# A change to a kernel

A Trainium2 kernel in Tile for eight cores. Each change is traced through the code before it is run; then its result is given, and at the end why.

## The reference

~~~python
import numpy as np
import jax
import jax.numpy as jnp
def _softmax(x, axis=-1):
    return jax.nn.softmax(x, axis=axis)
def _gelu(x):
    return jax.nn.gelu(x, approximate=True)
def _silu(x):
    return jax.nn.silu(x)
def _sigmoid(x):
    return jax.nn.sigmoid(x)
def _layernorm(x, axis=-1, eps=1e-05):
    m = jnp.mean(x, axis=axis, keepdims=True)
    v = jnp.var(x, axis=axis, keepdims=True)
    return (x - m) / jnp.sqrt(v + eps)
def _scatter_add(tgt, idx, src, axis=0):
    return tgt.at[idx].add(src)
def _segment_sum(src, seg, n):
    return jax.ops.segment_sum(src, seg, n)
kernel_name = 'mk_seq_postln_d1_jaxref_r8_d1ba2f'
def setup_float32(seed: int=0):
    np.random.seed(seed)
    _w = jnp.asarray
    def _L0_attn_setup():
        import jax, jax.numpy as jnp
        import numpy as np
        HIDDEN = 512
        NUM_HEADS = 32
        HEAD_DIM = HIDDEN // NUM_HEADS
        def _fp8_roundtrip(x):
            return x.astype(jnp.float8_e4m3fn).astype(jnp.float32)
        key = jax.random.key(0)
        ks = jax.random.split(key, 10)
        B, S = (2, 512)
        hidden_states = jax.random.normal(ks[0], (B, S, HIDDEN), dtype=jnp.float32)
        scale = 0.02
        def lin(kw, kb):
            w = jax.random.normal(kw, (HIDDEN, HIDDEN), dtype=jnp.float32) * scale
            b = jax.random.normal(kb, (HIDDEN,), dtype=jnp.float32) * scale
            return (w, b)
        wq, bq = lin(ks[1], ks[2])
        wk, bk = lin(ks[3], ks[4])
        wv, bv = lin(ks[5], ks[6])
        wl, bl = lin(ks[7], ks[8])
        wq, bq = (_fp8_roundtrip(wq), _fp8_roundtrip(bq))
        wk, bk = (_fp8_roundtrip(wk), _fp8_roundtrip(bk))
        wv, bv = (_fp8_roundtrip(wv), _fp8_roundtrip(bv))
        return {'hidden_states': hidden_states, 'wq': wq, 'bq': bq, 'wk': wk, 'bk': bk, 'wv': wv, 'bv': bv, 'wl': wl, 'bl': bl}
    _L0_attn_in = _L0_attn_setup()
    def _L0_ffn_setup():
        import jax, jax.numpy as jnp
        import numpy as np
        import math
        B, S, IN, OUT = (4, 256, 512, 512)
        E, R, K = (8, 64, 128)
        SCALE = 64.0 / 64.0
        MULTIPLIER = 1.0
        key = jax.random.key(0)
        ks = jax.random.split(key, 6)
        return {'x': jax.random.normal(ks[0], (B, S, IN), jnp.float32), 'W_org': jax.random.normal(ks[1], (OUT, IN), jnp.float32) * 0.02, 'lora_down': jax.random.normal(ks[2], (E, IN, R), jnp.float32) * 0.02, 'lora_up': jax.random.normal(ks[3], (E, R, OUT), jnp.float32) * 0.02, 'lora_keys': jax.random.normal(ks[4], (E, K), jnp.float32), 'Wq': jax.random.normal(ks[5], (K, IN), jnp.float32) * 0.02}
    _L0_ffn_in = _L0_ffn_setup()
    _d = {'L0_attn_hidden_states': _L0_attn_in['hidden_states'], 'L0_attn_wq': _L0_attn_in['wq'], 'L0_attn_bq': _L0_attn_in['bq'], 'L0_attn_wk': _L0_attn_in['wk'], 'L0_attn_bk': _L0_attn_in['bk'], 'L0_attn_wv': _L0_attn_in['wv'], 'L0_attn_bv': _L0_attn_in['bv'], 'L0_attn_wl': _L0_attn_in['wl'], 'L0_attn_bl': _L0_attn_in['bl'], 'L0_ffn_W_org': _L0_ffn_in['W_org'], 'L0_ffn_lora_down': _L0_ffn_in['lora_down'], 'L0_ffn_lora_up': _L0_ffn_in['lora_up'], 'L0_ffn_lora_keys': _L0_ffn_in['lora_keys'], 'L0_ffn_Wq': _L0_ffn_in['Wq']}
    _x0 = _d['L0_attn_hidden_states']
    _d['L0_attn_hidden_states'] = jax.random.normal(jax.random.fold_in(jax.random.key(0), 1), (4, 256, 512), dtype=_x0.dtype)
    del _x0
    return _d
def reference_float32(L0_attn_hidden_states, L0_attn_wq, L0_attn_bq, L0_attn_wk, L0_attn_bk, L0_attn_wv, L0_attn_bv, L0_attn_wl, L0_attn_bl, L0_ffn_W_org, L0_ffn_lora_down, L0_ffn_lora_up, L0_ffn_lora_keys, L0_ffn_Wq):
    def _L0_attn_ref(hidden_states, wq, bq, wk, bk, wv, bv, wl, bl):
        import jax, jax.numpy as jnp
        import numpy as np
        HIDDEN = 512
        NUM_HEADS = 32
        HEAD_DIM = HIDDEN // NUM_HEADS
        def _fp8_roundtrip(x):
            return x.astype(jnp.float8_e4m3fn).astype(jnp.float32)
        B, S, E = hidden_states.shape
        H, D = (NUM_HEADS, HEAD_DIM)
        q = (hidden_states @ wq.T + bq).reshape(B, S, H, D)
        k = (hidden_states @ wk.T + bk).reshape(B, S, H, D)
        v = (hidden_states @ wv.T + bv).reshape(B, S, H, D)
        latent = hidden_states @ wl.T + bl
        scores = jnp.einsum('bshd,bstd->bsht', q, k) / np.sqrt(D).astype(np.float32)
        probs = jax.nn.softmax(scores, axis=-1)
        context = jnp.einsum('bsht,bstd->bshd', probs, v).reshape(B, S, E)
        return context
    def _L0_ffn_ref(x, W_org, lora_down, lora_up, lora_keys, Wq):
        import jax, jax.numpy as jnp
        import numpy as np
        import math
        B, S, IN, OUT = (4, 256, 512, 512)
        E, R, K = (8, 64, 128)
        SCALE = 64.0 / 64.0
        MULTIPLIER = 1.0
        base = jnp.einsum('bsi,oi->bso', x, W_org)
        q = jnp.einsum('bi,ki->bk', x.mean(axis=1), Wq)
        scores = jnp.einsum('bk,ek->be', q, lora_keys) / math.sqrt(K)
        coeffs = jax.nn.softmax(scores, axis=-1)
        h = jnp.einsum('bsi,eir->bser', x, lora_down)
        delta = jnp.einsum('be,bser,ero->bso', coeffs, h, lora_up)
        return base + delta * (SCALE * MULTIPLIER)
    x = L0_attn_hidden_states
    x = _layernorm(x + _L0_attn_ref(x, L0_attn_wq, L0_attn_bq, L0_attn_wk, L0_attn_bk, L0_attn_wv, L0_attn_bv, L0_attn_wl, L0_attn_bl), axis=-1)
    x = _layernorm(x + _L0_ffn_ref(x, L0_ffn_W_org, L0_ffn_lora_down, L0_ffn_lora_up, L0_ffn_lora_keys, L0_ffn_Wq), axis=-1)
    return x
_drawn_inputs = setup_float32
def setup_float32(seed=0):
    import zlib
    import numpy as np
    out = dict(_drawn_inputs(seed))
    spreads = {}
    factors = {'L0_attn_wq': 3.133,
     'L0_attn_bq': 8.0,
     'L0_attn_wk': 2.825,
     'L0_attn_bk': 8.0,
     'L0_attn_bv': 8.0,
     'L0_ffn_lora_keys': 8.0,
     'L0_ffn_Wq': 8.0}
    for name, (base, spread) in spreads.items():
        noise = np.random.default_rng([zlib.crc32(name.encode()), seed]).standard_normal(out[name].shape)
        drawn = base * np.exp(spread * noise) if base else spread * noise
        out[name] = jnp.asarray(drawn.astype(out[name].dtype))
    for name, factor in factors.items():
        out[name] = (out[name] * factor).astype(out[name].dtype)
    return out
def setup_inputs():
    return {k: jnp.asarray(v).astype(jnp.bfloat16) for k, v in setup_float32(0).items()}
def reference(**inputs):
    out = reference_float32(**{k: v.astype(jnp.float32) for k, v in inputs.items()})
    return jax.tree.map(lambda v: v.astype(jnp.bfloat16), out)
~~~

## The kernel

This version passes the check below.

~~~python
from contextlib import ExitStack
import concourse.bass as bass
import concourse.tile as tile
from concourse import mybir
from concourse.libnrt import get_dma_mask_from_physical, logical_to_physical_core_id
from concourse.masks import make_identity
BF = mybir.dt.bfloat16
F32 = mybir.dt.float32
ACT = mybir.ActivationFunctionType
ALU = mybir.AluOpType
AX = mybir.AxisListType
ET = mybir.EngineType
MESH = ("core_a", "core_b")
EPS = 1e-5
def input_shard_spec():
    return {"L0_attn_hidden_states": (MESH, "hbm", None)}
def _route(arm, rank):
    node = arm.logical - arm.logical % 8 + rank
    phys = logical_to_physical_core_id(node)
    return phys % 8, arm.pa.rid, get_dma_mask_from_physical(arm.pa.phys, phys)
def kernel(tc: tile.TileContext, ins: dict, outs: list) -> None:
    nc = tc.nc
    x_d = ins["L0_attn_hidden_states"][:].flatten_outer_dims()
    w_d = [ins["L0_attn_w" + c][:].rearrange("(p c) i -> p c i", c=4) for c in "qkv"]
    wo_d = ins["L0_ffn_W_org"][:]
    down_d = ins["L0_ffn_lora_down"][:]
    up_d = ins["L0_ffn_lora_up"][:]
    keys_d = ins["L0_ffn_lora_keys"][:]
    fq_d = ins["L0_ffn_Wq"][:]
    out_d = outs[0][:].flatten_outer_dims()
    with tc.sbuf_pool(name="sb", bufs=1) as sb, tc.psum_pool(name="ps", bufs=1) as psp:
        keep = [psp.tile([128, 512], F32, name="bank%d" % b) for b in range(4)]
        early = tc.psum_pool(name="early", bufs=1)
        pool = early.__enter__()
        bank = [pool.tile([128, 512], F32, name="early%d" % b) for b in range(4)] + keep
        half = [b[:].bitcast(BF) for b in bank]
        recv = sb.tile([128, 8], F32, name="recv")
        gath = [sb.tile([128, 512], BF, name="gath%d" % r) for r in range(8)]
        mine = sb.tile([128, 512], BF, name="mine")
        coll = tc.collective(
            replica_groups=[list(range(8))],
            shared_outs=[recv[:]] + [g[:] for g in gath[1:]],
            sems=8,
        )
        order = tc.manual_schedule(engines={ET.PE, ET.Activation, ET.DVE, ET.SP})
        with order, ExitStack() as stack:
            x = sb.tile([128, 512], BF, name="x")
            w = [sb.tile([128, 4, 512], BF, name="w%d" % j) for j in range(3)]
            wz = sb.tile([128, 512], BF, name="wz")
            nc.vector.memset(wz[:], 0.0)
            bias = [sb.tile([128, 512], BF, name="bias%d" % j) for j in range(3)]
            for j in range(3):
                nc.vector.memset(bias[j][:], 0.0)
            ones = sb.tile([128, 128], BF, name="ones")
            nc.vector.memset(ones[:], 1.0)
            ident = sb.tile([128, 128], BF, name="ident")
            make_identity(nc, ident[:])
            nc.sync.dma_start(out=x[:], in_=x_d)
            for j, (c, queue) in enumerate(zip("qkv", (nc.sync, nc.sync, nc.gpsimd))):
                queue.dma_start(out=bias[j][0:1, :], in_=ins["L0_attn_b" + c][:].unsqueeze(0))
            fq = sb.tile([128, 512], BF, name="fq")
            keys = sb.tile([8, 128], BF, name="keys")
            wo = sb.tile([128, 4, 512], BF, name="wo")
            down = sb.tile([128, 8, 4, 64], BF, name="down")
            up = sb.tile([128, 4, 512], BF, name="up")
            for j in range(1, 3):
                for hf in range(2):
                    nc.sync.dma_start(
                        out=w[j][:, hf * 2 : hf * 2 + 2], in_=w_d[j][:, hf * 2 : hf * 2 + 2]
                    )
            nc.sync.dma_start(out=wo[:], in_=wo_d.rearrange("(c p) i -> p c i", p=128))
            nc.sync.dma_start(out=fq[:], in_=fq_d)
            nc.sync.dma_start(out=keys[:], in_=keys_d)
            nc.sync.dma_start(
                out=down[:].rearrange("p e c r -> p e (c r)"),
                in_=down_d.rearrange("e (p c) r -> p e (c r)", c=4),
            )
            nc.sync.dma_start(
                out=up[:],
                in_=up_d.rearrange("e r o -> (e r) o").rearrange("(c p) o -> p c o", p=128),
            )
            eps = sb.tile([128, 1], F32, name="eps")
            nc.vector.memset(eps[:], EPS)
            V = sb.tile([128, 32, 17], BF, name="V")
            nc.vector.memset(V[:, :, 16:17], 1.0)
            pmask = sb.tile([128, 2], F32, name="pmask")
            nc.vector.tensor_reduce(
                out=pmask[:],
                in_=ident[:].rearrange("p (a par d) -> p par a d", par=2, d=16),
                axis=AX.XY,
                op=ALU.add,
            )
            cc = stack.enter_context(coll)
            sem_x, sem_g = cc.sems[0], cc.sems
            for hf in range(2):
                nc.scalar.dma_start(
                    out=w[0][:, hf * 2 : hf * 2 + 2], in_=w_d[0][:, hf * 2 : hf * 2 + 2]
                )
            nc.scalar.preload_act_table_set("natural_log_exp_and_others")
            def vcopy(out, in_):
                nc.vector.tensor_copy(out=out, in_=in_)
            def acopy(out, in_):
                nc.scalar.copy(out=out, in_=in_)
            def busy(b, n):
                for _ in range(n):
                    nc.tensor.matmul(
                        bank[b][:], lhsT=wz[:, 0:128], rhs=wz[:], start=True, stop=True
                    )
            PS = {(0, 0): 4, (0, 1): 5, (1, 0): 6, (1, 1): 7, (2, 0): 0, (2, 1): 1}
            TB = {(0, 0): 0, (0, 1): 2, (1, 0): 0, (1, 1): 2, (2, 0): 0, (2, 1): 2}
            ps = {
                key: bank[b][:, 0:256].rearrange("p (c n) -> p c n", c=2) for key, b in PS.items()
            }
            def bias_mm(j, hf, start):
                nc.tensor.matmul(
                    ps[j, hf],
                    lhsT=ident[:, 0:1].to_broadcast([128, 128]),
                    rhs=bias[j][:].rearrange("p (q c) -> p c q", c=4)[:, hf * 2 : hf * 2 + 2],
                    start=start,
                    stop=not start,
                )
            busy(7, 3)
            xT = sb.tile([128, 4, 128], BF, name="xT")
            xTj = sb.tile([128, 4, 128], BF, name="xTj")
            hx = [half[b][:, 0:512].rearrange("p (c n) -> p c n", c=4) for b in range(8)]
            idj = ident[:].rearrange("p (tb j r) -> p j tb r", tb=4, j=4)
            for ic in range(4):
                nc.tensor.transpose(
                    hx[ic // 2][:, ic % 2, :], x[:, ic * 128 : (ic + 1) * 128], ident[:]
                )
            for ic in range(4):
                nc.tensor.transpose(hx[2][:, ic, :], x[:, ic * 128 : (ic + 1) * 128], idj)
            vcopy(xT[:, 0:2], hx[0][:, 0:2])
            acopy(xT[:, 2:4], hx[1][:, 0:2])
            vcopy(xTj[:], hx[2])
            wT = {}
            def trans_w(j, hf):
                for ic in range(4):
                    hb = half[TB[j, hf] + ic // 2].rearrange("p (i k m) -> p i k m", i=4, k=2)
                    for k in range(2):
                        nc.tensor.transpose(
                            hb[:, ic % 2, k, :],
                            w[j][:, hf * 2 + k, ic * 128 : (ic + 1) * 128],
                            ident[:],
                        )
                wT[j, hf] = sb.tile([128, 4, 2, 128], BF, name="wT%d%d" % (j, hf))
            def evac_w(j, hf, part):
                b = TB[j, hf] + part
                (vcopy, acopy)[part](
                    wT[j, hf][:, part * 2 : part * 2 + 2].rearrange("p i k m -> p (i k m)"),
                    half[b][:, 0:512],
                )
            hd = [sb.tile([128, 32, 16], BF, name="hd%d" % j) for j in range(2)]
            tm = {}
            def proj_mm(j, hf, first=False, last=True, ics=range(4)):
                for ic in ics:
                    nc.tensor.matmul(
                        ps[j, hf],
                        lhsT=(xTj if j == 2 else xT)[:, ic, :],
                        rhs=wT[j, hf][:, ic],
                        start=first and ic == 0,
                        stop=last and ic == 3,
                    )
            def proj_tm(j, hf, eng):
                tm[j, hf] = sb.tile([128, 2, 128], BF, name="tm%d%d" % (j, hf))
                eng(tm[j, hf][:], ps[j, hf])
            def proj_hd(j, hf):
                if j < 2:
                    out = hd[j][:, :, hf * 8 : hf * 8 + 8].rearrange("p t (c q) -> p c q t", c=2)
                else:
                    out = V[:, :, 0:16].rearrange("p t (q c) -> p c q t", c=4)
                    out = out[:, hf * 2 : hf * 2 + 2]
                nc.vector.transpose(out=out, in_=tm[j, hf][:].rearrange("p c (h q) -> p c q h", q=4))
            def dT(j, jj, b, k):
                nc.tensor.transpose(
                    hx[b][:, k, :],
                    hd[j][:, jj * 8 : jj * 8 + 8, :].rearrange("p t d -> p (t d)"),
                    ident[:],
                )
            trans_w(0, 0)
            evac_w(0, 0, 0)
            evac_w(0, 0, 1)
            trans_w(0, 1)
            evac_w(0, 1, 0)
            evac_w(0, 1, 1)
            trans_w(1, 0)
            evac_w(1, 0, 0)
            evac_w(1, 0, 1)
            bias_mm(0, 0, True)
            proj_mm(0, 0)
            proj_tm(0, 0, acopy)
            trans_w(1, 1)
            evac_w(1, 1, 0)
            evac_w(1, 1, 1)
            proj_hd(0, 0)
            bias_mm(0, 1, True)
            proj_mm(0, 1)
            proj_tm(0, 1, acopy)
            proj_hd(0, 1)
            bias_mm(1, 0, True)
            proj_mm(1, 0)
            proj_tm(1, 0, acopy)
            proj_hd(1, 0)
            bias_mm(1, 1, True)
            proj_mm(1, 1)
            proj_tm(1, 1, acopy)
            proj_hd(1, 1)
            qs = sb.tile([128, 4, 128], BF, name="qs")
            for jj in range(4):
                dT(0, jj, 4, jj)
            acopy(qs[:], hx[4])
            trans_w(2, 0)
            evac_w(2, 0, 0)
            for jj in range(4):
                dT(1, jj, 5 + jj // 3, jj % 3)
            trans_w(2, 1)
            ks = sb.tile([128, 4, 4, 2, 32], BF, name="ks")
            for e in range(2):
                nc.vector.tensor_scalar(
                    out=ks[:, 0:3, :, e, :],
                    in0=hx[5][:, 0:3].rearrange("p j (tb t) -> p j tb t", tb=4),
                    scalar1=pmask[:, e : e + 1],
                    scalar2=None,
                    op0=ALU.mult,
                )
                nc.scalar.activation(
                    ks[:, 3:4, :, e, :],
                    hx[6][:, 0:1].rearrange("p j (tb t) -> p j tb t", tb=4),
                    ACT.Copy,
                    scale=pmask[:, e : e + 1],
                )
            evac_w(2, 1, 0)
            evac_w(2, 0, 1)
            evac_w(2, 1, 1)
            S = [bank[4 + rg] for rg in range(4)]
            for rg in range(4):
                for j in range(4):
                    for tb in range(4):
                        nc.tensor.matmul(
                            S[rg][tb * 32 : tb * 32 + 32, 0:256].rearrange(
                                "p (e j t) -> p j e t", e=2, j=4
                            )[:, j],
                            lhsT=qs[rg * 32 : rg * 32 + 32, j, tb * 32 : tb * 32 + 32],
                            rhs=ks[rg * 32 : rg * 32 + 32, j, tb],
                            start=j == 0,
                            stop=False,
                            skip_group_check=True,
                        )
            nm = sb.tile([128, 4, 8], BF, name="nm")
            P = [sb.tile([128, 2, 128], BF, name="P%d" % rg) for rg in range(4)]
            PT = sb.tile([128, 4, 2, 128], BF, name="PT")
            def neg_max(rg):
                nc.vector.tensor_reduce(
                    out=nm[:, rg, :],
                    in_=S[rg][:, 0:256].rearrange("p (s t) -> p s t", t=32),
                    axis=AX.X,
                    op=ALU.max,
                    negate=True,
                )
            def sub_max(rg, act=True):
                nc.tensor.matmul(
                    S[rg][:, 0:256],
                    lhsT=ident[:],
                    rhs=nm[:, rg, :].unsqueeze(2).to_broadcast([128, 8, 32]),
                    start=False,
                    stop=True,
                    skip_group_check=True,
                )
                if act:
                    exp_p(rg)
            def exp_p(rg):
                nc.scalar.activation(
                    P[rg][:].rearrange("p b m -> p (b m)"), S[rg][:, 0:256], ACT.Exp, scale=0.25
                )
            def trans_p(rg):
                for e in range(2):
                    nc.tensor.transpose(hx[4 + rg][:, e, :], P[rg][:, e, :], ident[:])
            proj_mm(2, 0, first=True, last=False)
            bias_mm(2, 0, False)
            keysT = sb.tile([128, 2, 2, 4], BF, name="keysT")
            kps = bank[2][:, 0:16]
            for k in range(4):
                nc.tensor.matmul(
                    kps[:, k * 4 : k * 4 + 4],
                    lhsT=keys[:],
                    rhs=ident[0:8, (k // 2 + k) % 2 : 8 : 2],
                    start=True,
                    stop=True,
                )
            nc.scalar.activation(
                keysT[:].rearrange("p k m c -> p (k m c)"), kps, ACT.Copy,
                scale=128.0**-0.5 / 256.0,
            )
            proj_tm(2, 0, acopy)
            gps = bank[2][:, 64:128].rearrange("p (c e) -> p c e", c=4)
            gT = sb.tile([128, 4, 16], BF, name="gT")
            proj_mm(2, 1, first=True, last=False, ics=(0, 1))
            for c in range(4):
                nc.tensor.matmul(
                    gps[:, c, :],
                    lhsT=fq[:, c::4],
                    rhs=keysT[:].rearrange("p k m c -> p (k m c)"),
                    start=True,
                    stop=True,
                )
            acopy(gT[:], gps)
            neg_max(0)
            sub_max(0)
            neg_max(1)
            proj_mm(2, 1, first=False, last=False, ics=(2, 3))
            sub_max(1)
            bias_mm(2, 1, False)
            proj_tm(2, 1, acopy)
            for rg in range(2, 4):
                neg_max(rg)
                sub_max(rg)
                trans_p(rg - 2)
            proj_hd(2, 0)
            vcopy(PT[:, 0], hx[4][:, 0:2])
            proj_hd(2, 1)
            acopy(PT[:, 1], hx[5][:, 0:2])
            trans_p(2)
            vcopy(PT[:, 2], hx[6][:, 0:2])
            trans_p(3)
            acopy(PT[:, 3], hx[7][:, 0:2])
            early.__exit__(None, None, None)
            xv = x[:].rearrange("p (h d) -> p h d", d=16)
            dh = [slice(0, 8), slice(8, 16)]
            Y = [keep[2 + hf][:, 0:256].rearrange("p (h d) -> p h d", d=8) for hf in range(2)]
            def trans_wo(c, b):
                for oc in range(4):
                    nc.tensor.transpose(hx[b][:, oc, :], wo[:, oc, c::4], ident[:])
            def evac_wo(c, b):
                acopy(woT[:, c], half[b][:, 0:512])
            with tc.psum_pool(name="mid", bufs=1) as mid:
                O = mid.tile([128, 4, 512], F32, name="O")
                for rg in range(4):
                    for e in range(2):
                        for tb in range(4):
                            for j in range(4):
                                a = rg * 2 + e
                                nc.tensor.matmul(
                                    O[tb * 32 : tb * 32 + 32, j, a * 17 : a * 17 + 17],
                                    lhsT=PT[j * 32 : j * 32 + 32, rg, e, tb * 32 : tb * 32 + 32],
                                    rhs=V[j * 32 : j * 32 + 32, tb * 8 + a, :],
                                    start=True,
                                    stop=True,
                                )
                for hf in range(2):
                    nc.tensor.matmul(
                        Y[hf], lhsT=ident[:], rhs=xv[:, :, dh[hf]], start=True, stop=False
                    )
                woT = sb.tile([128, 4, 512], BF, name="woT")
                for c in range(2):
                    trans_wo(c, 4 + c)
                    evac_wo(c, 4 + c)
                rinv = sb.tile([128, 4, 8], F32, name="rinv")
                C = sb.tile([128, 4, 8, 16], BF, name="C")
                Ov = O[:, :, 0:136].rearrange("p j (a d) -> p j a d", d=17)
                nc.vector.reciprocal(rinv[:], Ov[:, :, :, 16])
                for hf in range(2):
                    ds = slice(hf * 8, hf * 8 + 8)
                    nc.vector.tensor_tensor(
                        out=C[:, :, :, ds],
                        in0=Ov[:, :, :, ds],
                        in1=rinv[:].unsqueeze(3).to_broadcast([128, 4, 8, 8]),
                        op=ALU.mult,
                    )
            ctx = sb.tile([128, 32, 16], BF, name="ctx")
            late = tc.psum_pool(name="late", bufs=1)
            pool = late.__enter__()
            bank = [pool.tile([128, 512], F32, name="late%d" % b) for b in range(4)] + keep
            half = [b[:].bitcast(BF) for b in bank]
            hx = [h[:, 0:512].rearrange("p (c n) -> p c n", c=4) for h in half]
            def busy2(b, n):
                for _ in range(n):
                    nc.tensor.matmul(
                        bank[b][:], lhsT=wz[:, 0:128], rhs=wz[:], start=True, stop=True
                    )
            st = sb.tile([128, 2, 6], F32, name="sta")
            ybf = sb.tile([128, 512], BF, name="ybf")
            Z = [bank[2 + hf][:, 0:256].rearrange("p (h d) -> p h d", d=8) for hf in range(2)]
            for hf in range(2):
                nc.tensor.matmul(
                    Z[hf], lhsT=ident[:], rhs=xv[:, :, dh[hf]], start=True, stop=False
                )
            for hf in range(2):
                ds = dh[hf]
                nc.vector.transpose(
                    out=ctx[:, :, ds].rearrange("p h d -> p d h"),
                    in_=C[:].rearrange("p j a d -> p d (j a)")[:, ds],
                )
                for t in (Y, Z):
                    nc.tensor.matmul(
                        t[hf], lhsT=ident[:], rhs=ctx[:, :, ds], start=False, stop=True
                    )
                acopy(ybf[:].rearrange("p (h d) -> p h d", d=16)[:, :, ds], Z[hf])
            trans_wo(2, 0)
            gsp = bank[3][:, 256:272]
            for c in range(4):
                nc.tensor.matmul(gsp, lhsT=ones[:], rhs=gT[:, c, :], start=c == 0, stop=c == 3)
            trans_wo(3, 1)
            gsum = sb.tile([128, 16], BF, name="gsum")
            for hf in range(2):
                nc.vector.bn_stats(out=st[:, hf, :], in_=keep[2 + hf][:, 0:256])
            mv = sb.tile([128, 2], F32, name="mva")
            nc.vector.bn_aggr(out=mv[:], in_=st[:])
            yc = sb.tile([128, 512], BF, name="yc")
            lv = sb.tile([128, 2], F32, name="lv")
            r = sb.tile([128, 1], BF, name="r")
            nrm = sb.tile([128, 1], BF, name="nrm")
            negm = sb.tile([128, 1], F32, name="negm")
            nc.scalar.activation(lv[:, 0:1], mv[:, 1:2], ACT.Ln, bias=eps[:])
            nc.scalar.activation(r[:], lv[:, 0:1], ACT.Exp, scale=-0.5)
            nc.vector.tensor_scalar(
                out=yc[:], in0=ybf[:], scalar1=mv[:, 0:1], scalar2=None, op0=ALU.subtract
            )
            nc.vector.tensor_scalar(
                out=negm[:], in0=mv[:, 0:1], scalar1=-1.0, scalar2=None, op0=ALU.mult
            )
            for q in range(2):
                vcopy(woT[:, 2, q * 256 : q * 256 + 256], half[0][:, q * 256 : q * 256 + 256])
            nc.scalar.activation(nrm[:], r[:], ACT.Copy, scale=negm[:])
            acopy(gsum[:], gsp)
            ycT = sb.tile([128, 4, 128], BF, name="ycT")
            for c in range(2):
                nc.tensor.transpose(hx[4][:, c, :], yc[:, c::4], ident[:])
            for c in range(4):
                nc.tensor.matmul(
                    bank[2][:, c : c + 1], lhsT=ybf[:, c::4], rhs=r[:], start=True, stop=True
                )
            for c in range(2, 4):
                nc.tensor.transpose(hx[5][:, c - 2, :], yc[:, c::4], ident[:])
            acopy(ycT[:, 0:2], hx[4][:, 0:2])
            yb = sb.tile([128, 4], BF, name="yb")
            vcopy(yb[:], bank[2][:, 0:4])
            for q in range(2):
                vcopy(woT[:, 3, q * 256 : q * 256 + 256], half[1][:, q * 256 : q * 256 + 256])
            acopy(ycT[:, 2:4], hx[5][:, 0:2])
            U = [bank[b][:, 0:256] for b in (6, 7)]
            os = [slice(0, 256), slice(256, 512)]
            for hf in range(2):
                nc.tensor.matmul(U[hf], lhsT=ident[:], rhs=yc[:, os[hf]], start=True, stop=False)
            sc = bank[3][:, 0:16]
            nc.tensor.matmul(
                sc, lhsT=nrm[:].to_broadcast([128, 128]), rhs=gsum[:], start=True, stop=False
            )
            for c in range(4):
                nc.tensor.matmul(
                    sc,
                    lhsT=yb[:, c : c + 1].to_broadcast([128, 128]),
                    rhs=gT[:, c, :],
                    start=False,
                    stop=c == 3,
                )
            part = sb.tile([128, 8], F32, name="part")
            vcopy(part[0:64, :], sc[0:64, 0:8])
            vcopy(part[64:128, :], sc[64:128, 8:16])
            n_x = None
            for arm in tc.SwitchCoreId([ET.Pool], n=128):
                pid, rid, mask = _route(arm, (arm.logical % 8) ^ 1)
                mask &= -mask
                n_x = bin(mask).count("1")
                cc.remote_dma(
                    recv[:], part[:], remote_sem=sem_x, pid=pid, routing_id=rid, dma_engine_mask=mask
                )
            cc.wait_inc(sem_x, n_x, acquire=[recv[:]])
            h = sb.tile([128, 512], BF, name="h")
            for hf, b in enumerate((0, 2)):
                for ic in range(4):
                    nc.tensor.matmul(
                        bank[b][:, 0:256].rearrange("p (e r) -> p e r", e=4),
                        lhsT=ycT[:, ic, :],
                        rhs=down[:, hf * 4 : hf * 4 + 4, ic, :],
                        start=ic == 0,
                        stop=ic == 3,
                    )
                (vcopy, acopy)[hf](h[:, hf * 256 : hf * 256 + 256], bank[b][:, 0:256])
            hb = [hx[(4, 5)[c % 2]][:, c // 2, :] for c in range(4)]
            def base_mm(ic):
                for hf in range(2):
                    nc.tensor.matmul(
                        U[hf], lhsT=ycT[:, ic, :], rhs=woT[:, ic, os[hf]], start=False, stop=False
                    )
            base_mm(0)
            for c in range(4):
                nc.tensor.transpose(hb[c], h[:, c * 128 : c * 128 + 128], ident[:])
                if c % 2:
                    base_mm(c // 2 + 1)
            base_mm(3)
            eps2 = sb.tile([128, 1], F32, name="eps2")
            nc.vector.tensor_scalar(
                out=eps2[:], in0=mv[:, 1:2], scalar1=EPS, scalar2=EPS, op0=ALU.add, op1=ALU.mult
            )
            tot = sb.tile([128, 8], F32, name="tot")
            gm = sb.tile([128, 1], F32, name="gm")
            nc.vector.tensor_tensor_reduce(
                out=tot[:], in0=part[:], in1=recv[:], scale=-1.0, scalar=3.0e38,
                op0=ALU.add, op1=ALU.min, accum_out=gm[:],
            )
            ge = sb.tile([128, 8], F32, name="ge")
            gs = sb.tile([128, 1], F32, name="gs")
            nc.scalar.activation(ge[:], tot[:], ACT.Exp, bias=gm[:], scale=-1.0, accum_out=gs[:])
            cf = sb.tile([128, 4], F32, name="cf")
            nc.vector.reciprocal(gs[:], gs[:])
            nc.scalar.activation(cf[:], ge[:, 0:4], ACT.Copy, scale=gs[:])
            hT = [sb.tile([128, 128], BF, name="hT%d" % c) for c in range(4)]
            for c in (0, 2):
                nc.vector.tensor_scalar(
                    out=hT[c][:],
                    in0=hb[c],
                    scalar1=ge[:, c : c + 1],
                    scalar2=gs[:],
                    op0=ALU.mult,
                    op1=ALU.mult,
                )
                nc.scalar.activation(
                    hT[c + 1][:], hb[c + 1], ACT.Copy, scale=cf[:, c + 1 : c + 2]
                )
            st2 = sb.tile([128, 2, 6], F32, name="stb")
            for c, hf in ((0, 0), (1, 0), (0, 1), (2, 0), (3, 0), (1, 1), (2, 1), (3, 1)):
                nc.tensor.matmul(
                    U[hf],
                    lhsT=hT[c][:],
                    rhs=up[:, c, hf * 256 : hf * 256 + 256],
                    start=False,
                    stop=c == 3,
                )
            ubf = sb.tile([128, 512], BF, name="ubf")
            for hf in range(2):
                nc.vector.bn_stats(out=st2[:, hf, :], in_=U[hf])
                acopy(ubf[:, os[hf]], U[hf])
            mv2 = sb.tile([128, 2], F32, name="mvb")
            nc.vector.bn_aggr(out=mv2[:], in_=st2[:])
            r2 = sb.tile([128, 1], F32, name="r2")
            nc.scalar.activation(lv[:, 1:2], mv2[:, 1:2], ACT.Ln, bias=eps2[:])
            nc.scalar.activation(r2[:], lv[:, 1:2], ACT.Exp, scale=-0.5)
            nc.vector.tensor_scalar(
                out=mine[:],
                in0=ubf[:],
                scalar1=mv2[:, 0:1],
                scalar2=r2[:],
                op0=ALU.subtract,
                op1=ALU.mult,
            )
            for arm in tc.SwitchCoreId([ET.Pool, ET.SP, ET.Activation], n=128):
                rk = arm.logical % 8
                if rk:
                    if rk % 2 == 0:
                        nc.gpsimd.tensor_copy(out=mine[0:1, 0:1], in_=mine[0:1, 0:1])
                    pid, rid, mask = _route(arm, 0)
                    cc.remote_dma(
                        gath[rk][:], mine[:], remote_sem=sem_g[rk], pid=pid, routing_id=rid,
                        dma_engine_mask=mask,
                    )
                else:
                    nc.sync.dma_start(out=out_d[0:128, :], in_=mine[:])
                    for k, s in enumerate((1, 3, 5, 4, 7, 2, 6)):
                        src = logical_to_physical_core_id(arm.logical + s)
                        n = bin(get_dma_mask_from_physical(src, arm.pa.phys)).count("1")
                        cc.wait_inc(sem_g[s], n, acquire=[gath[s][:]])
                        q = nc.scalar if k in (1, 3) else nc.sync
                        q.dma_start(out=out_d[s * 128 : (s + 1) * 128, :], in_=gath[s][:])
            late.__exit__(None, None, None)
~~~

## The check

Each version is built for the chip and then run in the instruction-level simulator with its race detector on. The run must end, and the outputs must be finite and agree with the reference within bounds. A version can fail by a data race, a semaphore race, a deadlock, NaN or inf, wrong values, a read of memory that it has not written, or a refusal by the build. The simulator fills memory that was never written with NaN and refuses most reads of bytes that still belong to an earlier tile. Tile gives a tile its slot at its first write; tiles of one tag take their slots in the order in which the code first writes them, while other ready work may be reordered; a deadlock over slots is found when the kernel is built.

## Change 1, to the kernel above

~~~diff
--- before.py
+++ after.py
@@ -213,6 +213,7 @@
             evac_w(2, 0, 0)
             for jj in range(4):
                 dT(1, jj, 5 + jj // 3, jj % 3)
+            evac_w(2, 0, 1)
             trans_w(2, 1)
             ks = sb.tile([128, 4, 4, 2, 32], BF, name="ks")
             for e in range(2):
@@ -230,8 +231,22 @@
                     scale=pmask[:, e : e + 1],
                 )
             evac_w(2, 1, 0)
-            evac_w(2, 0, 1)
             evac_w(2, 1, 1)
+            keysT = sb.tile([128, 2, 2, 4], BF, name="keysT")
+            kps = bank[7][:, 256:272]
+            for k in range(4):
+                nc.tensor.matmul(
+                    kps[:, k * 4 : k * 4 + 4],
+                    lhsT=keys[:],
+                    rhs=ident[0:8, (k // 2 + k) % 2 : 8 : 2],
+                    start=True,
+                    stop=True,
+                )
+            nc.scalar.activation(
+                keysT[:].rearrange("p k m c -> p (k m c)"), kps, ACT.Copy,
+                scale=128.0**-0.5 / 256.0,
+            )
+            proj_mm(2, 0, first=True, last=False, ics=(0, 1, 2))
             S = [bank[4 + rg] for rg in range(4)]
             for rg in range(4):
                 for j in range(4):
@@ -275,26 +290,11 @@
             def trans_p(rg):
                 for e in range(2):
                     nc.tensor.transpose(hx[4 + rg][:, e, :], P[rg][:, e, :], ident[:])
-            proj_mm(2, 0, first=True, last=False)
+            proj_mm(2, 0, last=False, ics=(3,))
             bias_mm(2, 0, False)
-            keysT = sb.tile([128, 2, 2, 4], BF, name="keysT")
-            kps = bank[2][:, 0:16]
-            for k in range(4):
-                nc.tensor.matmul(
-                    kps[:, k * 4 : k * 4 + 4],
-                    lhsT=keys[:],
-                    rhs=ident[0:8, (k // 2 + k) % 2 : 8 : 2],
-                    start=True,
-                    stop=True,
-                )
-            nc.scalar.activation(
-                keysT[:].rearrange("p k m c -> p (k m c)"), kps, ACT.Copy,
-                scale=128.0**-0.5 / 256.0,
-            )
             proj_tm(2, 0, acopy)
-            gps = bank[2][:, 64:128].rearrange("p (c e) -> p c e", c=4)
+            gps = bank[2][:, 0:64].rearrange("p (c e) -> p c e", c=4)
             gT = sb.tile([128, 4, 16], BF, name="gT")
-            proj_mm(2, 1, first=True, last=False, ics=(0, 1))
             for c in range(4):
                 nc.tensor.matmul(
                     gps[:, c, :],
@@ -304,25 +304,29 @@
                     stop=True,
                 )
             acopy(gT[:], gps)
+            proj_mm(2, 1, first=True, last=False, ics=(0, 1))
             neg_max(0)
             sub_max(0)
+            proj_mm(2, 1, last=False, ics=(2,))
             neg_max(1)
-            proj_mm(2, 1, first=False, last=False, ics=(2, 3))
             sub_max(1)
+            proj_mm(2, 1, last=False, ics=(3,))
             bias_mm(2, 1, False)
             proj_tm(2, 1, acopy)
-            for rg in range(2, 4):
-                neg_max(rg)
-                sub_max(rg)
-                trans_p(rg - 2)
+            neg_max(2)
+            sub_max(2)
+            trans_p(0)
+            neg_max(3)
+            sub_max(3)
+            trans_p(1)
+            trans_p(2)
             proj_hd(2, 0)
             vcopy(PT[:, 0], hx[4][:, 0:2])
             proj_hd(2, 1)
-            acopy(PT[:, 1], hx[5][:, 0:2])
-            trans_p(2)
-            vcopy(PT[:, 2], hx[6][:, 0:2])
+            vcopy(PT[:, 1], hx[5][:, 0:2])
+            acopy(PT[:, 2], hx[6][:, 0:2])
             trans_p(3)
-            acopy(PT[:, 3], hx[7][:, 0:2])
+            vcopy(PT[:, 3], hx[7][:, 0:2])
             early.__exit__(None, None, None)
             xv = x[:].rearrange("p (h d) -> p h d", d=16)
             dh = [slice(0, 8), slice(8, 16)]
@@ -379,22 +383,15 @@
                     )
             st = sb.tile([128, 2, 6], F32, name="sta")
             ybf = sb.tile([128, 512], BF, name="ybf")
-            Z = [bank[2 + hf][:, 0:256].rearrange("p (h d) -> p h d", d=8) for hf in range(2)]
-            for hf in range(2):
-                nc.tensor.matmul(
-                    Z[hf], lhsT=ident[:], rhs=xv[:, :, dh[hf]], start=True, stop=False
-                )
             for hf in range(2):
                 ds = dh[hf]
                 nc.vector.transpose(
                     out=ctx[:, :, ds].rearrange("p h d -> p d h"),
                     in_=C[:].rearrange("p j a d -> p d (j a)")[:, ds],
                 )
-                for t in (Y, Z):
-                    nc.tensor.matmul(
-                        t[hf], lhsT=ident[:], rhs=ctx[:, :, ds], start=False, stop=True
-                    )
-                acopy(ybf[:].rearrange("p (h d) -> p h d", d=16)[:, :, ds], Z[hf])
+                nc.tensor.matmul(
+                    Y[hf], lhsT=ident[:], rhs=ctx[:, :, ds], start=False, stop=True
+                )
             trans_wo(2, 0)
             gsp = bank[3][:, 256:272]
             for c in range(4):
@@ -403,6 +400,7 @@
             gsum = sb.tile([128, 16], BF, name="gsum")
             for hf in range(2):
                 nc.vector.bn_stats(out=st[:, hf, :], in_=keep[2 + hf][:, 0:256])
+                acopy(ybf[:].rearrange("p (h d) -> p h d", d=16)[:, :, dh[hf]], Y[hf])
             mv = sb.tile([128, 2], F32, name="mva")
             nc.vector.bn_aggr(out=mv[:], in_=st[:])
             yc = sb.tile([128, 512], BF, name="yc")
~~~

### Trace

1. The hunks in the diff's order.
   - `evac_w(2, 0, 1)` moves up, before `trans_w(2, 1)`: ACT reads bank 1.
   - The `keysT` block moves ahead of the S matmuls. `kps` goes from bank 2 columns 0:16 to bank 7 columns 256:272. `proj_mm(2, 0, ..., ics=(0, 1, 2))` also goes ahead of S (bank 0).
   - The later `proj_mm(2, 0)` keeps only ic 3. `gps` moves to bank 2 columns 0:64.
   - `proj_mm(2, 1)` (bank 1) is split into (0,1), (2), (3) between the `neg_max`/`sub_max` calls.
   - The rg loop is unrolled, `trans_p(2)` moves earlier, and PT copies 1, 2 and 3 change engine.
   - Z (late banks 2 and 3) is removed. `ybf` is now copied from Y (banks 6 and 7), after each `bn_stats`.

2. Early evacuation. `TB[2, 0]` is 0, so `trans_w(2, 0)` fills bank 0 (ic 0, 1) and bank 1 (ic 2, 3). `evac_w(2, 0, 1)` reads `half[1]` into `wT[2, 0][:, 2:4]`. `trans_w(2, 1)` writes banks 2 and 3 only. The transposes that the moved copy needs precede it, and all of `wT[2, 0]` is traced as written before `proj_mm(2, 0)` now reads ics 0, 1, 2.

3. `kps` in bank 7: who held those bytes? `PS[1, 1]` is 7, columns 0:256, and `proj_tm(1, 1, acopy)` reads it before `proj_hd(1, 1)`. Transposes `dT(1, jj, 5 + jj // 3, ...)` use banks 5 (jj 0..2) and 6 (jj 3), so bank 7 is idle. For k=0..3 the writes go to columns 256:260 up to 268:272, each with `start=True`. Each start clears bits over the bank but not data, as the Trainium skill's PSUM page states, so the finished columns survive. The ACT read of `kps` covers exactly the 16 written columns.

4. Does S[3] collide with `kps`? S[3] is also bank 7, columns 0:256, and its j=0 matmuls start with row tile 96 (`qs[96:128]`), whereas `kps` contracts over partitions 0:8. The Trainium skill's PSUM page warns that two TensorE writes from different row tiles into one bank collide, and that queue order does not settle that. Between them stands the `keysT` activation reading bank 7 on ACT. Bank tracking serializes two engines on one bank within a tensor even at disjoint columns, so S[3] waits for that read, and the read waits for the `kps` matmuls. The two row tiles therefore cannot overlap, and the read has finished before S[3] writes. S[3]'s bit clearing touches no running sum of `kps`, and `sub_max(3)` accumulates only on columns 0:256.

5. Other row tiles. S[rg] with rg 0, 1, 2 goes to banks 4, 5, 6, one row tile per bank. `proj_mm(2, 0)` goes to bank 0 with full K. Prior contents of banks 4, 5 and 6 are read by `acopy(qs)`, the `ks` tensor_scalar and the `ks` activation; those outputs are also operands of S. Those banks are ordered by data.

6. Accumulation in bank 0 across the split. The ic=0 matmul has `start=True`, ics 1 and 2 add, then S runs elsewhere, then ic=3 with `first` defaulting to False and `last=False`, then `bias_mm(2, 0, False)` with stop. Does any start land in bank 0 in between? `kps` is bank 7 and S is banks 4 to 7; none does. The sum holds four projections and one bias, and `proj_tm(2, 0)` follows. Bank 0's transposes were read by `evac_w(2, 0, 0)` earlier.

7. Bank 1 in four pieces: start at ic=0 in the (0,1) call; ic=2; ic=3; bias with stop. Intervening PE writes are `sub_max(0)` in bank 4 and `sub_max(1)` in bank 5. The (2,) and (3,) calls use `first=False`, so there is only one start. All four ics appear once.

8. `gps` is 4 × 16 = 64 columns of bank 2. Its old contents are `trans_w(2, 1)` part 0, read by `evac_w(2, 1, 0)`. `keysT` is written before. Each c has its own start and stop on 16 columns, none summed across c. `acopy(gT[:], gps)` reads 64 written columns. `gT` keeps its meaning: the scale and column order of `keysT` are textually unchanged.

9. Softmax tail. `trans_p(2)` now precedes the PT copies: it writes `hx[6]` over S[2] after `sub_max(2)` has called `exp_p(2)`, the last reader of S[2]. `trans_p(3)` writes bank 7 after `exp_p(3)`. PT copies read `hx[4]`..`hx[7]` after their transposes: DVE for 0, 1 and 3, ACT for 2. Both engines may read PSUM and write bf16 SBUF. Slices of PT are four distinct rg indices, all written before the O matmuls. Engine queues follow program order, and each wait points backwards, so no cycle arises.

10. Z removed: does anything still rely on Z's writes? Late bank 2 is next used by the `bank[2][:, c : c + 1]` matmuls with start, reading back 0:4. Late bank 3 is next used by `gsp` with start at c=0, reading 256:272, then `sc` with its own start. Late banks 0 to 3 now get first writes in the order 0, 3, 1, 2, each a separately named tile with its own slot, after O's readers release the mid pool. No read of unwritten late bytes appears.

11. Y as the source of `ybf`. Y[hf] starts with `ident` × `xv` in bank 6+hf, after PT copies 2 and 3 have read it, then adds `ctx` with stop: the same sum Z held. `trans_wo` 0 and 1 use banks 4 and 5, and `trans_wo(2, 0)` and `(3, 1)` use late 0 and 1, so Y's bits and data stay intact. The copy reads [128, 32, 8] and writes the strided [128, 32, 8] slice of `ybf`; hf 0 and 1 together fill all 512 columns before `yc` and the `ybf[:, c::4]` matmuls.

12. DVE `bn_stats` and ACT copy both read bank 6, then 7. The Trainium skill says reads against reads also collide in a bank. The same-bank tracking serializes the pair: copy hf 0 waits for `bn_stats` 0 while DVE goes to bank 7. U, written with start into banks 6 and 7, takes `yc` as operand, which needs `ybf` complete, so neither reader is overtaken.

13. Weighing: no fault survives. The riskiest new access is `kps` sharing bank 7 with S[3] across row tiles, closed by the `keysT` activation on `kps` standing between them under bank-level ordering. Next is the pair of readers on Y, closed likewise. The arithmetic keeps its terms and the forecast is a pass.

Verdict before the run: it passes the check (chance of passing: 90 in 100).

### Result

The version passed the check.

## Why change 1 passed

A near version gave wrong values:

~~~text
AssertionError: relative error 1.738637e-01 > 2e-2
assert 0.1738637078119372 < 0.02
~~~

From that version to this one:

~~~diff
--- before.py
+++ after.py
@@ -291,5 +291,6 @@
                 for e in range(2):
                     nc.tensor.transpose(hx[4 + rg][:, e, :], P[rg][:, e, :], ident[:])
-            proj_mm(2, 0, ics=(3,))
+            proj_mm(2, 0, last=False, ics=(3,))
+            bias_mm(2, 0, False)
             proj_tm(2, 0, acopy)
             gps = bank[2][:, 0:64].rearrange("p (c e) -> p c e", c=4)
@@ -310,5 +311,6 @@
             neg_max(1)
             sub_max(1)
-            proj_mm(2, 1, ics=(3,))
+            proj_mm(2, 1, last=False, ics=(3,))
+            bias_mm(2, 1, False)
             proj_tm(2, 1, acopy)
             neg_max(2)
@@ -353,11 +355,4 @@
                         Y[hf], lhsT=ident[:], rhs=xv[:, :, dh[hf]], start=True, stop=False
                     )
-                    nc.tensor.matmul(
-                        Y[hf],
-                        lhsT=ident[:, 0:1].to_broadcast([128, 128]),
-                        rhs=bias[2][:].rearrange("p (h d) -> p h d", d=16)[:, :, dh[hf]],
-                        start=False,
-                        stop=False,
-                    )
                 woT = sb.tile([128, 4, 512], BF, name="woT")
                 for c in range(2):
~~~

The easiest place to break is the V projection, now cut into pieces around the score and `sub_max` matmuls. Each piece has to leave the sum whole, and the value bias has to enter before the softmax weights are applied. The lines that keep it right are `proj_mm(2, 0, last=False, ics=(3,))` followed by `bias_mm(2, 0, False)`, and the same pair for `(2, 1)`, both ahead of `proj_tm`.

The rule comes from the reference. `jnp.einsum('bsht,bstd->bshd', probs, v)` sums over `t`, the heads of one position, so a head's context holds the bias averaged over all heads with weights `probs`. That head's own bias is only one weighted term of that average.

The near version dropped both `bias_mm` calls and added `bias[2]` to `Y[hf]`, viewed as "p (h d) -> p h d". Each head h thus got its own `bv[h, d]` unweighted. Passing a value bias through softmax is valid when attention runs over positions with one bias per head; here it is not. `'L0_attn_bv': 8.0` enlarges the term, and the run stopped at a relative error of 1.738637e-01 against 2e-2.

The other sharing, `kps` with S[3] in bank 7, is kept apart by the `keysT` activation, which reads `kps` between them.

The trace in hindsight. Steps 6 and 7 decide it: they count four projections, one start and one bias before `proj_tm` in banks 0 and 1, which is the sum the near version altered. The trace counted that bias without asking why it must stand before the attention. Step 4 rests on the bank-level ordering of two engines within a tensor; the pass shows no conflict reported on `kps` and S[3] in the simulator, and none on the paired readers of Y in step 12. No chip run of either is shown.

To carry over. When a projection's accumulation is split or its bias moved past an attention, check in the reference which axis the softmax sums over; here it sums over heads, so a per-head value bias cannot be added after it.
